# Evacuation split between VectorE and ScalarE, with per-half semaphores, new batch order and loads, and on-chip weight sorting through TensorE

A Trainium2 kernel in Tile, reviewed for correctness before it was run.

## The reference

~~~python
import numpy as np
import jax
import jax.numpy as jnp
def _softmax(x, axis=-1):
    return jax.nn.softmax(x, axis=axis)
def _gelu(x):
    return jax.nn.gelu(x, approximate=True)
def _silu(x):
    return jax.nn.silu(x)
def _sigmoid(x):
    return jax.nn.sigmoid(x)
def _layernorm(x, axis=-1, eps=1e-05):
    m = jnp.mean(x, axis=axis, keepdims=True)
    v = jnp.var(x, axis=axis, keepdims=True)
    return (x - m) / jnp.sqrt(v + eps)
def _scatter_add(tgt, idx, src, axis=0):
    return tgt.at[idx].add(src)
def _segment_sum(src, seg, n):
    return jax.ops.segment_sum(src, seg, n)
kernel_name = 'mk_cond_resid_d1_seqx_r2_f87d8e'
def setup_inputs(seed: int=0):
    np.random.seed(seed)
    _w = jnp.asarray
    def _rec_inputs():
        import jax
        import jax.numpy as jnp
        _rk = jax.random.key(seed)
        x = -7.109e-05 + 0.9999 * jax.random.normal(jax.random.fold_in(_rk, 1), (128, 128, 1024), jnp.float32)
        _lenS = 128 - jax.random.randint(jax.random.fold_in(_rk, 7), (128,), 0, max(1, 128 // 4) + 1, jnp.int32)
        _lenS2 = 128 - jax.random.randint(jax.random.fold_in(_rk, 8), (128,), 0, max(1, 128 // 4) + 1, jnp.int32)
        itok_B_0_7 = jax.random.randint(jax.random.fold_in(_rk, 11), (128,), 0, 8, jnp.int32)
        return (x, itok_B_0_7)
    x, itok_B_0_7 = _rec_inputs()
    def _L0_cond_setup():
        import jax, jax.numpy as jnp
        import numpy as np
        B, C, D, T, N_SUBJECTS = (128, 128, 128, 1024, 8)
        key = jax.random.key(seed)
        kx, ks, kw = jax.random.split(key, 3)
        x = jax.random.normal(kx, (B, C, T), dtype=jnp.float32)
        subjects = jax.random.randint(ks, (B,), 0, N_SUBJECTS, dtype=jnp.int64)
        weights = jax.random.normal(kw, (N_SUBJECTS, C, D), dtype=jnp.float32) * (1.0 / C ** 0.5)
        return {'x': x, 'subjects': subjects, 'weights': weights}
    _L0_cond_all = _L0_cond_setup()
    _L0_cond_in = {k: v for k, v in _L0_cond_all.items() if k in ('weights',)}
    del _L0_cond_all
    return {'x': x, 'itok_B_0_7': itok_B_0_7, 'L0_cond_weights': _L0_cond_in['weights']}
def reference(x, itok_B_0_7, L0_cond_weights):
    import jax
    import jax.numpy as jnp
    def _L0_cond_ref(x, subjects, weights):
        import jax, jax.numpy as jnp
        import numpy as np
        B, C, D, T, N_SUBJECTS = (128, 128, 128, 1024, 8)
        w = weights[subjects]
        out = jnp.einsum('bct,bcd->bdt', x, w)
        return out
    x = x + _L0_cond_ref(x, itok_B_0_7, L0_cond_weights)
    return x
_drawn_inputs = setup_inputs
def setup_inputs(seed=0):
    import zlib
    import numpy as np
    out = dict(_drawn_inputs(seed))
    spreads = {}
    factors = {}
    for name, (base, spread) in spreads.items():
        noise = np.random.default_rng([zlib.crc32(name.encode()), seed]).standard_normal(out[name].shape)
        drawn = base * np.exp(spread * noise) if base else spread * noise
        out[name] = jnp.asarray(drawn.astype(out[name].dtype))
    for name, factor in factors.items():
        out[name] = (out[name] * factor).astype(out[name].dtype)
    return out
~~~

## The kernel before

This version passed the check below.

~~~python
from contextlib import ExitStack
import concourse.bass as bass
import concourse.tile as tile
from concourse import mybir
from concourse._compat import with_exitstack
F32 = mybir.dt.float32
I32 = mybir.dt.int32
ALU = mybir.AluOpType
H = 2
P = 2
R = 2
N = 512
IN = 4
OUT = 8
BEHIND = 3
EARLY = 8
LAST = 8
PAIR = 2
WHOLE = 12
DMA = 16
IDLE = 8
ROWS = 4
ALIGN = 4096
QUEUES = {mybir.EngineType.SP: "qSPDynamicHW", mybir.EngineType.Activation: "qActDynamicHW"}
def transfer(nc, engine, out, in_):
    later, nc._always_lower_symbolic_ap = nc._always_lower_symbolic_ap, False
    ins, outs = engine.lower_ap_dma(in_), engine.lower_ap_dma(out)
    nc._always_lower_symbolic_ap = later
    return engine.add_instruction(
        mybir.InstDMACopy(
            name=nc.get_next_instruction_name(),
            engine=engine.engine,
            ins=ins,
            outs=outs,
            mode="Copy",
            cce_op=ALU.bypass,
            queue=QUEUES[engine.engine],
        )
    )
@with_exitstack
def kernel_body(
    ctx: ExitStack,
    tc: tile.TileContext,
    x: bass.AP,
    subjects: bass.AP,
    weights: bass.AP,
    out: bass.AP,
):
    nc = tc.nc
    B, C, T = x.shape
    S, _, D = weights.shape
    A = C // R
    Q = P * H
    NT = B // Q
    SIZE = R * T
    BANKS = SIZE // N
    def sbuf(name, *shape, dtype=F32):
        return ctx.enter_context(nc.sbuf_tensor(name, list(shape), dtype)).ap()
    same = sbuf("same", C, 1, R * D)
    index = sbuf("index", 1, B + 2 * Q, dtype=I32)
    ws = [[sbuf(f"w{u}{p}", C, 1, R * D) for p in range(P)] for u in range(1)]
    room = -(nc.sbuf_base + -nc.sbuf_base % 32) % ALIGN
    if room:
        sbuf("room", C, room // 4)
    x_in = sbuf("x_in", C, IN * P * SIZE)
    x_out = sbuf("x_out", C, OUT * P * SIZE)
    w_all = sbuf("w_all", C, S, R * D)
    ws += [[sbuf(f"w{u}{p}", C, 1, R * D) for p in range(P)] for u in range(1, 2)]
    w_raw = x_out[:A, (OUT * P - 1) * SIZE :]
    zeros = x_out[:, (OUT * P - 2) * SIZE : (OUT * P - 2) * SIZE + N]
    given, near, wrap = (
        x_out[:1, (OUT * P - 3) * SIZE + k * B : (OUT * P - 3) * SIZE + (k + 1) * B].bitcast(I32)
        for k in range(3)
    )
    ps = [
        ctx.enter_context(nc.psum_tensor(f"ps{p}", [C, BANKS, N], F32)).ap() for p in range(P)
    ]
    s_given = tc.alloc_semaphore("s_given")
    s_wall = tc.alloc_semaphore("s_wall")
    s_index = tc.alloc_semaphore("s_index")
    s_zeros = tc.alloc_semaphore("s_zeros")
    s_same = tc.alloc_semaphore("s_same")
    s_sort = tc.alloc_semaphore("s_sort")
    s_product = tc.alloc_semaphore("s_product")
    s_eaten = tc.alloc_semaphore("s_eaten")
    s_added = tc.alloc_semaphore("s_added")
    s_ready = tc.alloc_semaphore("s_ready")
    s_free = tc.alloc_semaphore("s_free")
    s_go = tc.alloc_semaphore("s_go")
    s_room = tc.alloc_semaphore("s_room")
    s_in = [tc.alloc_semaphore(f"s_in{k}") for k in range(IN)]
    s_out = [tc.alloc_semaphore(f"s_out{k}") for k in range(OUT)]
    stores = [(i, 1) for i in range(NT - WHOLE)]
    stores += [(i, PAIR) for i in range(NT - WHOLE, NT, PAIR)]
    stored, counts = {}, [0] * OUT
    for i, n in stores:
        counts[i % OUT] += DMA
        stored[i] = (n, counts[i % OUT])
    def load(i, p):
        at = (i % IN * P + p) * SIZE
        transfer(
            nc,
            nc.scalar,
            x_in[:, at : at + SIZE].rearrange("c (o f) -> c o f", o=1),
            x[i * Q : (i + 1) * Q].rearrange("(h p) (b r) t -> p h b (r t)", p=P, r=ROWS)[p],
        ).then_inc(s_in[i % IN], DMA)
    def store(i, n):
        at = i % OUT * P * SIZE
        return transfer(
            nc,
            nc.sync,
            out[i * Q : (i + n) * Q].rearrange("(g h) (a r) t -> (h a) g (r t)", h=H, r=R),
            x_out[:, at : at + n * P * SIZE].rearrange("a (o f) -> a o f", o=1),
        )
    def subjects_of(at):
        _, subject = nc.values_load_multi_w_load_instructions(
            index[0:1, at],
            engines=[mybir.EngineType.DVE],
            min_val=0,
            max_val=S - 1,
            skip_runtime_bounds_check_because="the index is clamped on the chip above",
        )
        return subject
    def place(u, subject):
        return [
            nc.vector.tensor_tensor(
                ws[u][p][h * A : (h + 1) * A],
                w_all[h * A : (h + 1) * A, bass.ds(subject[h * P + p], 1), :],
                same[h * A : (h + 1) * A],
                ALU.add,
            )
            for p in range(P)
            for h in range(H)
        ]
    def multiply(i):
        nc.tensor.wait_ge(s_go, 1).then_inc(s_go, -1)
        nc.tensor.wait_ge(s_ready, 1).then_inc(s_ready, -1)
        for b in range(BANKS):
            if b % 2 == 0:
                nc.tensor.wait_ge(s_free, 1).then_inc(s_free, -1)
            e, t = divmod(b * N, T)
            for r in range(R):
                for p in range(P):
                    for h in range(H):
                        rows = slice(h * A, (h + 1) * A)
                        at = (i % IN * P + p) * SIZE + r * T + t
                        mm = nc.tensor.matmul(
                            ps[h][p * A : (p + 1) * A, b],
                            ws[i % 2][p][rows, 0, r * D + e * A : r * D + (e + 1) * A],
                            x_in[rows, at : at + N],
                            start=r == 0,
                            stop=r == R - 1,
                        )
            if b % 2 == 1:
                mm.then_inc(s_product, 1)
    def copy(slot, p, half):
        at = slot * (P * SIZE) + (p * SIZE + half * T)
        return nc.vector.tensor_copy(
            x_out[:, bass.ds(at, T)],
            ps[p][:, half * (T // N) : (half + 1) * (T // N)].rearrange("d b n -> d (b n)"),
        )
    def sort(h):
        nc.vector.tensor_copy(
            w_all[h * A : (h + 1) * A].rearrange("c s (r e a) -> c (s r) e a", r=R, e=R),
            w_raw.rearrange("c (g a e) -> c g e a", a=D // R, e=R),
        ).then_inc(s_sort, 1)
    with tc.tile_critical():
        transfer(
            nc,
            nc.scalar,
            w_raw.rearrange("a (s f) -> a s f", s=S),
            weights.rearrange("s (a r) d -> a s (r d)", r=R),
        ).then_inc(s_wall, DMA)
        nc.sync.dma_start(given, subjects.rearrange("(o b) -> o b", o=1)).then_inc(s_given, DMA)
        nc.vector.memset(zeros, 0.0).then_inc(s_zeros, 1)
        nc.tensor.wait_ge(s_zeros, 1)
        for _ in range(IDLE):
            nc.tensor.matmul(ps[P - 1][:, BANKS - 1], zeros[:, :D], zeros, start=True, stop=True)
        nc.vector.memset(index[:, B:], 0).then_inc(s_index, 1)
        nc.gpsimd.wait_ge(s_zeros, 1)
        for h in range(H):
            if h:
                nc.gpsimd.wait_ge(s_same, h)
            nc.gpsimd.affine_select(
                same[:, 0, :],
                same[:, 0, :] if h else zeros[:, : R * D],
                [[2 * C, R], [-2 * C, R], [-1, A]],
                ALU.not_equal,
                1.0,
                base=-h * A,
                channel_multiplier=1,
            ).then_inc(s_same, 1)
        for i in range(NT):
            if i >= IN:
                nc.scalar.wait_ge(s_eaten, i - IN + 1)
            for p in range(P):
                load(i, p)
        nc.vector.wait_ge(s_given, DMA)
        nc.vector.tensor_scalar(near, given, -S, S - 1, ALU.max, ALU.min).then_inc(s_index, 1)
        nc.vector.wait_ge(s_index, 2)
        nc.vector.tensor_scalar(wrap, near, 0, S, ALU.is_lt, ALU.mult).then_inc(s_index, 1)
        nc.vector.wait_ge(s_index, 3)
        nc.vector.tensor_tensor(index[:, :B], near, wrap, ALU.add).then_inc(s_index, 1)
        nc.gpsimd.wait_ge(s_zeros, 1).then_inc(s_room, OUT)
        for i in range(NT):
            if i - OUT in stored:
                n, count = stored[i - OUT]
                nc.gpsimd.wait_ge(s_out[i % OUT], count).then_inc(s_room, n)
            nc.gpsimd.wait_ge(s_in[i % IN], DMA * P * (i // IN + 1)).then_inc(s_ready, 1)
        for i, n in stores[:-1]:
            nc.sync.wait_ge(s_added, i + n + (BEHIND if EARLY <= i < NT - LAST else 0))
            store(i, n).then_inc(s_out[i % OUT], DMA)
        nc.vector.wait_ge(s_index, 4)
        subject = subjects_of(slice(0, 2 * Q))
        nc.vector.wait_ge(s_wall, DMA)
        for h in range(H):
            sort(h)
        nc.vector.wait_ge(s_sort, H)
        nc.vector.wait_ge(s_same, H)
        for u in range(2):
            placed = place(u, subject[u * Q : (u + 1) * Q])
            placed[0].then_inc(s_free, 1)
            placed[-1].then_inc(s_go, 1)
        with nc.vector.Fori(0, NT // 2) as turn:
            for u in range(2):
                subject = subjects_of(bass.ds(turn * (2 * Q) + (u + 2) * Q, Q))
                slot = (turn * 2 + u) % OUT
                nc.vector.wait_ge(s_room, 1).then_inc(s_room, -1)
                for half in range(2):
                    nc.vector.wait_ge(s_product, 1).then_inc(s_product, -1)
                    for p in range(P):
                        copied = copy(slot, p, half)
                        if half and not p:
                            copied.then_inc(s_eaten, 1)
                    copied.then_inc(s_free, 1)
                placed = place(u, subject)
                placed[0].then_inc(s_added, 1)
                placed[-1].then_inc(s_go, 1)
        with nc.tensor.Fori(0, NT // IN):
            for i in range(IN):
                multiply(i)
    with tc.tile_critical() as waits:
        for i, n in stores[:-1]:
            if i >= NT - OUT:
                nc.scalar.wait_ge(s_out[i % OUT], stored[i][1])
    last = store(*stores[-1])
    tc.add_manual_dep(
        last.ins,
        waits.name,
        mybir.DependencyInfo(mybir.DependencyClass.NoSync, mybir.DependencyReason.SCHED_ONLY),
        reason="the end of the program waits for it",
    )
_INS = ["x", "itok_B_0_7", "L0_cond_weights"]
_OUTS = [((128, 128, 1024), "float32")]
def kernel(**inputs):
    import numpy as _np
    import concourse.bacc as _bacc
    import concourse.tile as _tile
    from concourse import mybir as _mybir
    from concourse.bass_utils import run_bass_kernel_spmd as _run
    nc = _bacc.Bacc("TRN2", target_bir_lowering=False, num_devices=1)
    arrays, args = {}, []
    for name in _INS:
        a = _np.ascontiguousarray(inputs[name])
        arrays[f"in_{name}_dram"] = a
        args.append(nc.dram_tensor(f"in_{name}_dram", a.shape, _mybir.dt.from_np(a.dtype), kind="ExternalInput").ap())
    for i, (shape, dtype) in enumerate(_OUTS):
        dt = _mybir.dt.from_np(_np.dtype(dtype))
        args.append(nc.dram_tensor(f"out_{i}_dram", shape, dt, kind="ExternalOutput").ap())
    with _tile.TileContext(nc) as tc:
        kernel_body(tc, *args)
    r = _run(nc, [arrays], core_ids=[0])
    return r.results[0]["out_0_dram"]
~~~

## The change

The version shares the PSUM evacuation between two engines: VectorE copies `ps[0]` and ScalarE copies `ps[1]`, each with its own product, free, added and room semaphores. Matmuls are reordered so that the four 64×64 tiles of the array work on different banks. Each load becomes one contiguous pair of batches, and ScalarE issues it from a runtime loop. The weights arrive in their natural layout and are spread over both partition halves by a selection matmul.

~~~diff
--- before.py
+++ after.py
@@ -11,16 +11,13 @@
 R = 2
 N = 512
 IN = 4
 OUT = 8
-BEHIND = 3
-EARLY = 8
-LAST = 8
 PAIR = 2
 WHOLE = 12
 DMA = 16
-IDLE = 8
-ROWS = 4
+IDLE = 6
+ROWS = 8
 ALIGN = 4096
 QUEUES = {mybir.EngineType.SP: "qSPDynamicHW", mybir.EngineType.Activation: "qActDynamicHW"}
 def transfer(nc, engine, out, in_):
     later, nc._always_lower_symbolic_ap = nc._always_lower_symbolic_ap, False
@@ -56,8 +53,9 @@
     BANKS = SIZE // N
     def sbuf(name, *shape, dtype=F32):
         return ctx.enter_context(nc.sbuf_tensor(name, list(shape), dtype)).ap()
     same = sbuf("same", C, 1, R * D)
+    mark = sbuf("mark", 1, 1)
     index = sbuf("index", 1, B + 2 * Q, dtype=I32)
     ws = [[sbuf(f"w{u}{p}", C, 1, R * D) for p in range(P)] for u in range(1)]
     room = -(nc.sbuf_base + -nc.sbuf_base % 32) % ALIGN
     if room:
@@ -65,9 +63,10 @@
     x_in = sbuf("x_in", C, IN * P * SIZE)
     x_out = sbuf("x_out", C, OUT * P * SIZE)
     w_all = sbuf("w_all", C, S, R * D)
     ws += [[sbuf(f"w{u}{p}", C, 1, R * D) for p in range(P)] for u in range(1, 2)]
-    w_raw = x_out[:A, (OUT * P - 1) * SIZE :]
+    w_raw = x_out[:, (OUT * P - 1) * SIZE : (OUT * P - 1) * SIZE + S * D]
+    pick = x_out[:, (OUT * P - 1) * SIZE + S * D :].rearrange("c (r p) -> c r p", p=C)[:, :R]
     zeros = x_out[:, (OUT * P - 2) * SIZE : (OUT * P - 2) * SIZE + N]
     given, near, wrap = (
         x_out[:1, (OUT * P - 3) * SIZE + k * B : (OUT * P - 3) * SIZE + (k + 1) * B].bitcast(I32)
         for k in range(3)
@@ -79,32 +78,37 @@
     s_wall = tc.alloc_semaphore("s_wall")
     s_index = tc.alloc_semaphore("s_index")
     s_zeros = tc.alloc_semaphore("s_zeros")
     s_same = tc.alloc_semaphore("s_same")
+    s_pick = tc.alloc_semaphore("s_pick")
+    s_picked = tc.alloc_semaphore("s_picked")
     s_sort = tc.alloc_semaphore("s_sort")
-    s_product = tc.alloc_semaphore("s_product")
+    s_ready = tc.alloc_semaphore("s_ready")
+    s_go = tc.alloc_semaphore("s_go")
     s_eaten = tc.alloc_semaphore("s_eaten")
-    s_added = tc.alloc_semaphore("s_added")
-    s_ready = tc.alloc_semaphore("s_ready")
-    s_free = tc.alloc_semaphore("s_free")
-    s_go = tc.alloc_semaphore("s_go")
-    s_room = tc.alloc_semaphore("s_room")
+    s_product, s_added, s_free, s_room = (
+        [tc.alloc_semaphore(f"s_{name}{p}") for p in range(P)]
+        for name in ("product", "added", "free", "room")
+    )
     s_in = [tc.alloc_semaphore(f"s_in{k}") for k in range(IN)]
     s_out = [tc.alloc_semaphore(f"s_out{k}") for k in range(OUT)]
     stores = [(i, 1) for i in range(NT - WHOLE)]
     stores += [(i, PAIR) for i in range(NT - WHOLE, NT, PAIR)]
     stored, counts = {}, [0] * OUT
     for i, n in stores:
         counts[i % OUT] += DMA
         stored[i] = (n, counts[i % OUT])
-    def load(i, p):
-        at = (i % IN * P + p) * SIZE
+    def load(k, p, turn=None):
+        at = (k % IN * P + p) * SIZE
+        first = k * Q + p * H
+        if turn is not None:
+            first = turn * (IN * Q) + first
         transfer(
             nc,
             nc.scalar,
-            x_in[:, at : at + SIZE].rearrange("c (o f) -> c o f", o=1),
-            x[i * Q : (i + 1) * Q].rearrange("(h p) (b r) t -> p h b (r t)", p=P, r=ROWS)[p],
-        ).then_inc(s_in[i % IN], DMA)
+            x_in[:, at : at + SIZE],
+            x[bass.ds(first, H)].rearrange("h (b r) t -> (h b) (r t)", r=ROWS),
+        ).then_inc(s_in[k % IN], DMA)
     def store(i, n):
         at = i % OUT * P * SIZE
         return transfer(
             nc,
@@ -124,9 +128,9 @@
     def place(u, subject):
         return [
             nc.vector.tensor_tensor(
                 ws[u][p][h * A : (h + 1) * A],
-                w_all[h * A : (h + 1) * A, bass.ds(subject[h * P + p], 1), :],
+                w_all[h * A : (h + 1) * A, bass.ds(subject[p * H + h], 1), :],
                 same[h * A : (h + 1) * A],
                 ALU.add,
             )
             for p in range(P)
@@ -135,50 +139,80 @@
     def multiply(i):
         nc.tensor.wait_ge(s_go, 1).then_inc(s_go, -1)
         nc.tensor.wait_ge(s_ready, 1).then_inc(s_ready, -1)
         for b in range(BANKS):
-            if b % 2 == 0:
-                nc.tensor.wait_ge(s_free, 1).then_inc(s_free, -1)
-            e, t = divmod(b * N, T)
+            if b < BANKS // 2:
+                for p in range(P):
+                    nc.tensor.wait_ge(s_free[p], 1 + p).then_inc(s_free[p], -1 - p)
             for r in range(R):
                 for p in range(P):
                     for h in range(H):
+                        bank = b * 2 % BANKS + (b * 2 // BANKS + h) % 2
+                        e, t = divmod(bank * N, T)
                         rows = slice(h * A, (h + 1) * A)
+                        cols = slice((h ^ p) * A, ((h ^ p) + 1) * A)
                         at = (i % IN * P + p) * SIZE + r * T + t
                         mm = nc.tensor.matmul(
-                            ps[h][p * A : (p + 1) * A, b],
+                            ps[p][cols, bank],
                             ws[i % 2][p][rows, 0, r * D + e * A : r * D + (e + 1) * A],
                             x_in[rows, at : at + N],
                             start=r == 0,
                             stop=r == R - 1,
                         )
-            if b % 2 == 1:
-                mm.then_inc(s_product, 1)
-    def copy(slot, p, half):
-        at = slot * (P * SIZE) + (p * SIZE + half * T)
+                        if r == R - 1 and b >= BANKS // 2:
+                            mm.then_inc(s_product[p], 1)
+    def half_of(slot, half):
+        at = slot * (P * SIZE) + half * T
+        banks = slice(half * (T // N), (half + 1) * (T // N))
+        return at, banks
+    def copy(slot, half):
+        at, banks = half_of(slot, half)
         return nc.vector.tensor_copy(
-            x_out[:, bass.ds(at, T)],
-            ps[p][:, half * (T // N) : (half + 1) * (T // N)].rearrange("d b n -> d (b n)"),
-        )
-    def sort(h):
-        nc.vector.tensor_copy(
-            w_all[h * A : (h + 1) * A].rearrange("c s (r e a) -> c (s r) e a", r=R, e=R),
-            w_raw.rearrange("c (g a e) -> c g e a", a=D // R, e=R),
+            x_out[:, bass.ds(at, T)], ps[0][:, banks].rearrange("d b n -> d (b n)")
+        )
+    def swap(slot, half, h):
+        at, banks = half_of(slot, half)
+        return nc.scalar.copy(
+            x_out[h * A : (h + 1) * A, bass.ds(at + SIZE, T)],
+            ps[1][(1 - h) * A : (2 - h) * A, banks].rearrange("d b n -> d (b n)"),
+        )
+    def sort(engine, r):
+        engine(
+            w_all.rearrange("c s (r e a) -> c r s e a", r=R, e=R)[:, r],
+            ps[0][:, r * R : (r + 1) * R].rearrange("c g (s a e) -> c (g s) e a", a=A, e=R),
         ).then_inc(s_sort, 1)
+    def take(i):
+        slot = i % OUT if isinstance(i, int) else i
+        nc.scalar.wait_ge(s_room[1], 1).then_inc(s_room[1], -1)
+        for half in range(2):
+            nc.scalar.wait_ge(s_product[1], H).then_inc(s_product[1], -H)
+            for h in range(H):
+                swap(slot, half, h).then_inc(s_free[1], 1)
+        nc.scalar.copy(mark, mark).then_inc(s_added[1], 1)
     with tc.tile_critical():
+        load(0, 0)
         transfer(
             nc,
             nc.scalar,
-            w_raw.rearrange("a (s f) -> a s f", s=S),
-            weights.rearrange("s (a r) d -> a s (r d)", r=R),
+            w_raw.rearrange("c (s d) -> c s d", s=S),
+            weights.rearrange("s c d -> c s d"),
         ).then_inc(s_wall, DMA)
         nc.sync.dma_start(given, subjects.rearrange("(o b) -> o b", o=1)).then_inc(s_given, DMA)
         nc.vector.memset(zeros, 0.0).then_inc(s_zeros, 1)
         nc.tensor.wait_ge(s_zeros, 1)
         for _ in range(IDLE):
             nc.tensor.matmul(ps[P - 1][:, BANKS - 1], zeros[:, :D], zeros, start=True, stop=True)
         nc.vector.memset(index[:, B:], 0).then_inc(s_index, 1)
         nc.gpsimd.wait_ge(s_zeros, 1)
+        nc.gpsimd.affine_select(
+            pick.rearrange("c r (h b) -> c r h b", h=H),
+            zeros[:, : R * C].rearrange("c (r h b) -> c r h b", r=R, h=H),
+            [[-1, R], [0, H], [-R, A]],
+            ALU.not_equal,
+            1.0,
+            base=0,
+            channel_multiplier=1,
+        ).then_inc(s_pick, 1)
         for h in range(H):
             if h:
                 nc.gpsimd.wait_ge(s_same, h)
             nc.gpsimd.affine_select(
@@ -189,53 +223,73 @@
                 1.0,
                 base=-h * A,
                 channel_multiplier=1,
             ).then_inc(s_same, 1)
-        for i in range(NT):
-            if i >= IN:
-                nc.scalar.wait_ge(s_eaten, i - IN + 1)
+        for p in range(P):
+            nc.gpsimd.wait_ge(s_same, H).then_inc(s_room[p], OUT)
+        for k in range(IN):
             for p in range(P):
-                load(i, p)
+                if (k, p) != (0, 0):
+                    load(k, p)
+        nc.tensor.wait_ge(s_pick, 1)
+        nc.tensor.wait_ge(s_wall, DMA)
+        for r in range(R):
+            for g in range(S * D // N):
+                nc.tensor.matmul(
+                    ps[0][:, r * R + g],
+                    pick[:, r],
+                    w_raw[:, g * N : (g + 1) * N],
+                    start=True,
+                    stop=True,
+                ).then_inc(s_picked, 1)
+        nc.scalar.wait_ge(s_picked, S * D // N * R)
+        sort(nc.scalar.copy, 1)
+        with nc.scalar.Fori(0, NT // IN - 1) as turn:
+            for k in range(IN):
+                take((turn * IN + k) % OUT)
+                nc.scalar.wait_ge(s_eaten, 1).then_inc(s_eaten, -1)
+                for p in range(P):
+                    load(IN + k, p, turn)
+        for i in range(NT - IN, NT):
+            take(i)
         nc.vector.wait_ge(s_given, DMA)
         nc.vector.tensor_scalar(near, given, -S, S - 1, ALU.max, ALU.min).then_inc(s_index, 1)
         nc.vector.wait_ge(s_index, 2)
         nc.vector.tensor_scalar(wrap, near, 0, S, ALU.is_lt, ALU.mult).then_inc(s_index, 1)
         nc.vector.wait_ge(s_index, 3)
         nc.vector.tensor_tensor(index[:, :B], near, wrap, ALU.add).then_inc(s_index, 1)
-        nc.gpsimd.wait_ge(s_zeros, 1).then_inc(s_room, OUT)
         for i in range(NT):
             if i - OUT in stored:
                 n, count = stored[i - OUT]
-                nc.gpsimd.wait_ge(s_out[i % OUT], count).then_inc(s_room, n)
+                for p in range(P):
+                    nc.gpsimd.wait_ge(s_out[i % OUT], count).then_inc(s_room[p], n)
             nc.gpsimd.wait_ge(s_in[i % IN], DMA * P * (i // IN + 1)).then_inc(s_ready, 1)
         for i, n in stores[:-1]:
-            nc.sync.wait_ge(s_added, i + n + (BEHIND if EARLY <= i < NT - LAST else 0))
+            for p in range(P):
+                nc.sync.wait_ge(s_added[p], i + n)
             store(i, n).then_inc(s_out[i % OUT], DMA)
         nc.vector.wait_ge(s_index, 4)
         subject = subjects_of(slice(0, 2 * Q))
-        nc.vector.wait_ge(s_wall, DMA)
-        for h in range(H):
-            sort(h)
-        nc.vector.wait_ge(s_sort, H)
+        nc.vector.wait_ge(s_picked, S * D // N * R)
+        sort(nc.vector.tensor_copy, 0)
+        nc.vector.wait_ge(s_sort, R)
         nc.vector.wait_ge(s_same, H)
         for u in range(2):
             placed = place(u, subject[u * Q : (u + 1) * Q])
-            placed[0].then_inc(s_free, 1)
+            placed[0].then_inc(s_free[0], 1)
+            placed[1].then_inc(s_free[1], 2)
             placed[-1].then_inc(s_go, 1)
         with nc.vector.Fori(0, NT // 2) as turn:
             for u in range(2):
                 subject = subjects_of(bass.ds(turn * (2 * Q) + (u + 2) * Q, Q))
                 slot = (turn * 2 + u) % OUT
-                nc.vector.wait_ge(s_room, 1).then_inc(s_room, -1)
+                nc.vector.wait_ge(s_room[0], 1).then_inc(s_room[0], -1)
                 for half in range(2):
-                    nc.vector.wait_ge(s_product, 1).then_inc(s_product, -1)
-                    for p in range(P):
-                        copied = copy(slot, p, half)
-                        if half and not p:
-                            copied.then_inc(s_eaten, 1)
-                    copied.then_inc(s_free, 1)
+                    nc.vector.wait_ge(s_product[0], H).then_inc(s_product[0], -H)
+                    copied = copy(slot, half).then_inc(s_free[0], 1)
                 placed = place(u, subject)
-                placed[0].then_inc(s_added, 1)
+                placed[0].then_inc(s_added[0], 1)
+                placed[1].then_inc(s_eaten, 1)
                 placed[-1].then_inc(s_go, 1)
         with nc.tensor.Fori(0, NT // IN):
             for i in range(IN):
                 multiply(i)
~~~

## The check

The check is the build for the chip, then a run in the instruction-level simulator with its race detector on. The run must end, and the outputs must be finite and agree with the reference within bounds. The ways it can end:

A. it passes
B. a data race: two accesses to the same memory (SBUF, PSUM or DRAM) that nothing orders, a PSUM bank conflict among them
C. a semaphore race: a wait that different increments can meet, or an increment or clear that is not ordered with a wait and can change what the wait sees
D. deadlock or hang: instructions wait on each other for ever, whether the build finds the cycle, the simulator stops, or the run times out
E. NaN or inf turns up in an output or on the way
F. wrong values: finite, but they differ from the reference by more than the check allows
G. a read of memory that was never written or still holds another tile's data, or an access out of bounds
H. the build refuses the kernel: no space, an operand or instruction that the hardware rules do not allow, or a check of the builder such as low-precision accumulation
I. the chip stops the program with an error

## The review, before the run

**Layout.** `load` reads two whole batches in flat order, so row `c` of batch `h` lands on partition `64h + c//2` at free offset `(c%2)*1024 + t`. The largest runtime batch start is 6*16 + 28 + 2 = 126, and with `H` = 2 it stays inside 128. `place` uses `subject[p * H + h]`, and `store` writes batch `i*4 + 2g + h`, which agrees. For `p` = 1 the product of batch `h` sits in columns `(1-h)*A`, and `swap` moves it back. The selection matmul picks row `2b + r` for both halves, and `sort` reorders `d = 2a + e`. Values look right.

**PSUM.** The four `b` steps use banks (0,1), (2,3), (1,0), (3,2) for `h` = 0, 1. The two row tiles therefore never write one bank in the same step. The `start` regions are disjoint quadrants. `ps[0]` is reused after the sort only once DVE has passed `wait_ge(s_sort, R)`. Safe.

**Counts.**
- `s_free[0]` starts at 2 and gains 2 per tile; PE takes 2.
- `s_free[1]` starts at 4 and gains 4; PE takes 4.
- `s_product[p]` gains 2 per half and loses 2.
- `s_room[p]` receives 8 + 20 + 4 = 32 for 32 takes.
- `s_eaten` receives 32 for 28 waits.
- No cycle of waits was found.

**Scratch in `x_out`.** `w_raw` and `pick` are read by PE before `s_picked`, which ScalarE awaits. `near` and `wrap` reach ScalarE's overwrite through `s_index`, `s_go` and `s_product[1]`. `zeros` is covered by `s_pick`, `s_same` and the product chain. Safe.

**`x_in` reuse.** ScalarE reloads a slot after `take`, which waits for the last `p` = 1 matmul. That is the last PE read of the tile. Safe.

**`ws` reuse: the least trusted place.** PE runs `for r`, `for p`, `for h`, and the increment is `mm.then_inc(s_product[p], 1)`.
- In the last step (`b` = 3, `r` = 1) the order is p0h0, p0h1, p1h0, p1h1.
- The second increment of `s_product[0]` comes from p0h1, with two matmuls still to run. Both read `ws[i % 2][1]`.
- DVE waits only on `s_product[0]`, does `copy(slot, half)`, then calls `place(u, subject)` for the same `u`.
- The third and fourth instructions of `place` overwrite `ws[u][1]` on partitions 0–63 and 64–127.
- DVE never waits on `s_product[1]`. `s_room[0]` tells only of a store eight tiles back. `s_go` points the other way.

Nothing orders PE's final reads of `ws[u][1]` with DVE's writes, on every trip. The copy and two placements probably take longer than the leftover matmuls, so the numbers may come out right. A detector that follows semaphores would still report it. The earlier version incremented `s_product` on the last matmul of both `p`, which closed this.

**`mark`.** `nc.scalar.copy(mark, mark)` has two weaknesses.
- Nothing writes `mark` first, so the first copy reads never-written memory, which is NaN in the simulator. The value never reaches `out`, but a strict check on reads or intermediates would object.
- Consecutive copies read and write the same word on ScalarE with no wait between them. `take(i+1)` is ordered only after the swaps of `take(i)`, not after its `mark` copy. The Trainium skill's VectorE page warns that same-engine order does not make read-after-write safe there. The code elsewhere places waits for such cases, such as `s_index` and `s_sort`.

In tile 0, ScalarE reaches `mark` after two half-width swaps. DVE reaches the third placement after one copy and two short adds, so the `ws` conflict likely comes first.

**Build.** `mark` takes 32 bytes out of the `room` padding, so SBUF stays near 206 KiB. The runtime source offset in `transfer` is new and a small risk.

Chances: A 9%, B 61%, C 3%, D 3%, E 9%, F 2%, G 9%, H 3%, I 1%.

Forecast: B.

## The result

The version read memory that it had not written, or went out of bounds.

~~~text
RuntimeError: Attempt to read data for sbuf tensor mark (id: 7) accessed memory that's uninitialized
~~~

## The repair

A later version passed the same check. Against the failing version:

~~~diff
--- before.py
+++ after.py
@@ -54,7 +54,7 @@
     def sbuf(name, *shape, dtype=F32):
         return ctx.enter_context(nc.sbuf_tensor(name, list(shape), dtype)).ap()
     same = sbuf("same", C, 1, R * D)
-    mark = sbuf("mark", 1, 1)
+    mark = sbuf("mark", 1, OUT)
     index = sbuf("index", 1, B + 2 * Q, dtype=I32)
     ws = [[sbuf(f"w{u}{p}", C, 1, R * D) for p in range(P)] for u in range(1)]
     room = -(nc.sbuf_base + -nc.sbuf_base % 32) % ALIGN
@@ -144,7 +144,7 @@
                 for p in range(P):
                     nc.tensor.wait_ge(s_free[p], 1 + p).then_inc(s_free[p], -1 - p)
             for r in range(R):
-                for p in range(P):
+                for p in reversed(range(P)):
                     for h in range(H):
                         bank = b * 2 % BANKS + (b * 2 // BANKS + h) % 2
                         e, t = divmod(bank * N, T)
@@ -187,7 +187,7 @@
             nc.scalar.wait_ge(s_product[1], H).then_inc(s_product[1], -H)
             for h in range(H):
                 swap(slot, half, h).then_inc(s_free[1], 1)
-        nc.scalar.copy(mark, mark).then_inc(s_added[1], 1)
+        nc.scalar.copy(mark[:, bass.ds(slot, 1)], same[:1, 0, :1]).then_inc(s_added[1], 1)
     with tc.tile_critical():
         load(0, 0)
         transfer(
~~~

## Which parts matter

Each of these was run through the same check:

- only the part of the repair at lines 57 to 57 (from `mark = sbuf("mark", 1, 1)`) of the failing version: read memory that it had not written, or went out of bounds, as before
- only the part of the repair at lines 147 to 147 (from `for p in range(P):`) of the failing version: read memory that it had not written, or went out of bounds, as before
- only the part of the repair at lines 190 to 190 (from `nc.scalar.copy(mark, mark).then_inc(s_added[1], 1)`) of the failing version: was refused by the build ("IndexError: For AP AP { tensor: Py(0x7f4588bb1800), offset: Int(0), ap: BoxedI64Pairs([[1, 1], [1, 1]]), const_val: None, runtime_checks: RuntimeChecks(None), dep_tracking_offset: None }, index DynSlice(start=RuntimeValue(val=BinaryOp(left=RuntimeValue(val=BinaryOp(left=RuntimeValue(val=RegisterHandles(handles=(RegisterHandle(name="Activation_Activation_tile_subject_residual_kernel_fori_97_i_snap_100", engine=Activation),)), min_val=0, max_val=6, guaranteed_mod_val=0, out_of_modulus=1), right=RuntimeValue(val=4, min_val=4, max_val=4, guaranteed_mod_val=0")
- the repair without its part at lines 57 to 57 (from `mark = sbuf("mark", 1, 1)`) of the failing version: was refused by the build ("IndexError: For AP AP { tensor: Py(0x7f37282a1800), offset: Int(0), ap: BoxedI64Pairs([[1, 1], [1, 1]]), const_val: None, runtime_checks: RuntimeChecks(None), dep_tracking_offset: None }, index DynSlice(start=RuntimeValue(val=BinaryOp(left=RuntimeValue(val=BinaryOp(left=RuntimeValue(val=RegisterHandles(handles=(RegisterHandle(name="Activation_Activation_tile_subject_residual_kernel_fori_97_i_snap_100", engine=Activation),)), min_val=0, max_val=6, guaranteed_mod_val=0, out_of_modulus=1), right=RuntimeValue(val=4, min_val=4, max_val=4, guaranteed_mod_val=0")
- the repair without its part at lines 147 to 147 (from `for p in range(P):`) of the failing version: failed with a data race ("RaceCondition: Single-core race (core 0) / WRITE(w01) without proper synchronization with prior op READ(w01) which is PE instruction #41, but this WRITE is only synchronized with PE instructions through #40. / Prior Instruction I-501 :  PE Matmult out=[dt.float32@ps1_set+132608:[[2048, 64], [1, 512]]] in=[dt.float32@x_in_set+3584:[[16384, 64], [1, 512]], dt.float32@w01_set+192:[[256, 64], [1, 64]]] start_tensor_calc=False stop_tensor_calc=True tile_size=(64, 64) tile_position=(0, 64)  update:S[s_product1]++1")
- the repair without its part at lines 190 to 190 (from `nc.scalar.copy(mark, mark).then_inc(s_added[1], 1)`) of the failing version: read memory that it had not written, or went out of bounds, as before

## Why

**The fault.** `mark = sbuf("mark", 1, 1)` reserves one word. The only other line that names it is `nc.scalar.copy(mark, mark).then_inc(s_added[1], 1)` in `take`. No memset, DMA or other instruction fills it, so the copy's source has no writer before its first execution.

**Order of events.** ScalarE enters its `Fori`, and the first trip calls `take` with `k` = 0.
1. It passes `wait_ge(s_room[1], 1)`, which GpSimd has raised by `OUT`.
2. For each of two halves it waits for `s_product[1]` and issues two swaps.
3. It issues the copy, which reads `mark` before it writes it.

The tool stops with "Attempt to read data for sbuf tensor mark (id: 7) accessed memory that's uninitialized". The message names no trip, but by code order the first copy already has the fault. The copied value is read only by the next such copy and reaches no output. The instruction only carries the increment of `s_added[1]` after the swaps.

**What removes it.** The line-190 change takes the source from `same[:1, 0, :1]`. GpSimd writes `same`, and the existing `nc.gpsimd.wait_ge(s_same, H).then_inc(s_room[p], OUT)` puts that write before every `take`. Without this part the run fails as before. This cures the read: the source is now written and ordered.

**What goes with it.** The same line writes `mark[:, bass.ds(slot, 1)]`. The slot runs from 0 to 7, so one column is not enough. The line-190 change alone, and the repair without line 57, are both refused with an `IndexError`. Line 57, `mark = sbuf("mark", 1, OUT)`, makes the new index legal. Alone it fails as before.

With one column per slot, a column is written again eight tiles later. That write follows the `s_added[1]`, store, `s_out` and `s_room[1]` chain. Whether a single column with the new source would pass was not run.

**What belongs to another fault.** Line 147, `for p in reversed(range(P)):`, does not cure the read of `mark`. Alone it fails as before, but the repair without it fails with a data race on `w01`. The tool's line can be matched to the code:
- Tile position (0, 64) means `h` = 0, `p` = 1.
- `w01_set+192` is `r*D + e*A` with `r` = 1, `e` = 1.
- `x_in_set+3584` is 2048 + 1024 + 512, which is the last step, `b` = 3.
- Six idle matmuls, four selection matmuls and 32 for tile 0 make 42. Counting matmuls only, from 1, numbers 39 to 42 are p0h0, p0h1, p1h0, p1h1.

The last increment of `s_product[0]` for tile 0 is on number 40. DVE waits for no more than that before `place` overwrites `ws[0][1]`, while number 41 may still be reading it. With the reversed order, `p` = 0 comes last, so `s_product[0]` covers every read of the weights.

**Not settled.** The failing version holds both faults, and so does the run with only line 57 changed. Neither reports the race. The outputs do not show whether that is because the copy comes earlier in simulated time or because the two checks act at different moments. A smaller change aimed at `mark` alone, such as one memset of `mark` ordered before ScalarE's first copy, was not run.

## On a chip

By the code, the unwritten read itself should do no harm: the word is copied onto itself, nothing else reads it, and only the completion increment matters. No chip run is shown, and nothing shown says that a chip objects to such a read. The separate `w01` race, hidden behind it, could give wrong products on a chip if the write landed while matmuls were still reading.

## The review in hindsight

The review named the cause: "Nothing writes `mark` first, so the first copy reads never-written memory". It chose B because it expected its other finding, the `ws` race, to be reported first. That race is real. The repair without line 147 fails on one of the two matmuls, and on the tensor, that the review pointed at.

The step that the outcome did not bear out is "DVE reaches the third placement after one copy and two short adds, so the `ws` conflict likely comes first". It set this against "two half-width swaps", as if those were short. Each swap covers 64 partitions but all `T` = 1024 columns, and the Trainium skill's VectorE page gives costs that grow with free-dimension elements.

By that page's table, two swaps from PSUM are about 2 × (172 + 1024)/1.2, or 1990 ns. One DVE copy is (120 + 1024)/0.96, or 1190 ns. By its fp32 `tensor_tensor` formula, two 256-column adds are about 850 ns more, for roughly 2040 ns. From a common start that is near a tie. If ScalarE were still on its first-half swaps when the second products came, DVE would lead, so these costs do not settle the order.

It also treated an objection to the read as conditional on "a strict check on reads", and gave G only 9%. The two lines that mention `mark` make the unwritten read certain on its first execution.

## What to carry to other kernels

When an instruction is added only to carry a semaphore increment, check that its source has been written and that the write is ordered before it: the simulator refuses the read even if the value is never used. When one completion semaphore is split into several, list every buffer the old one protected. The run without the loop reversal shows weights that are read only for `ps[1]`, but overwritten after a wait on `s_product[0]`, losing their cover this way. When two faults are certain, compare costs in free-dimension elements, not partitions, before betting on which comes first, and allow that the tool may not report them in order of simulated time.
